# A change to a kernel

A Trainium2 kernel in raw Bass. Each change is traced through the code before it is run; then its result is given, and at the end why.

## The inputs

From the reference program:

~~~python
kernel_name = 'mk_gps_d1_gnn_r8_e12f5e'
~~~

The reference program's inputs, by name, type and shape:

~~~text
x: float32 [1250, 512]
src: int32 [41250]
dst: int32 [41250]
L0_gnn_W_self: float32 [512, 512]
L0_gnn_W_neigh: float32 [512, 512]
L0_gnn_b: float32 [512]
L0_mix_W_qkv: float32 [1536, 512]
L0_mix_b_qkv: float32 [1536]
L0_mix_W_out: float32 [512, 512]
L0_mix_b_out: float32 [512]
L0_ffn_router_w1: float32 [128, 512]
L0_ffn_router_b1: float32 [128]
L0_ffn_router_w2: float32 [8, 128]
L0_ffn_router_b2: float32 [8]
L0_ffn_norm_s_w: float32 [512]
L0_ffn_norm_s_b: float32 [512]
L0_ffn_norm_t_w: float32 [512]
L0_ffn_norm_t_b: float32 [512]
L0_ffn_sp_in_w: float32 [4, 1536, 512]
L0_ffn_sp_in_b: float32 [4, 1536]
L0_ffn_sp_out_w: float32 [4, 512, 512]
L0_ffn_sp_out_b: float32 [4, 512]
L0_ffn_tq_w: float32 [4, 512, 512]
L0_ffn_tq_b: float32 [4, 512]
L0_ffn_tk_w: float32 [4, 512, 512]
L0_ffn_tk_b: float32 [4, 512]
L0_ffn_tv_w: float32 [4, 512, 512]
L0_ffn_tv_b: float32 [4, 512]
L0_ffn_tp_w: float32 [4, 512, 512]
L0_ffn_tp_b: float32 [4, 512]
L0_ffn_cross_in_w: float32 [1536, 512]
L0_ffn_cross_in_b: float32 [1536]
L0_ffn_cross_out_w: float32 [512, 512]
L0_ffn_cross_out_b: float32 [512]
L0_ffn_norm_mlp_w: float32 [512]
L0_ffn_norm_mlp_b: float32 [512]
L0_ffn_mlp_w1: float32 [2048, 512]
L0_ffn_mlp_b1: float32 [2048]
L0_ffn_mlp_w2: float32 [512, 2048]
L0_ffn_mlp_b2: float32 [512]
~~~

## The kernel

This version passes the check below. Parts that the changes do not touch are left out, as marked.

~~~python
import numpy as np
from contextlib import ExitStack
import concourse.bass as bass
from concourse import mybir
F32 = mybir.dt.float32
F32R = mybir.dt.float32r
F16 = mybir.dt.float16
BF16 = mybir.dt.bfloat16
I32 = mybir.dt.int32
ACT = mybir.ActivationFunctionType
ALU = mybir.AluOpType
AX = mybir.AxisListType
NODES, D, HEADS, EXPERTS = 1250, 512, 8, 4
HD = D // HEADS
SCALE = HD ** -0.5
TOK = 125
NT = NODES // TOK
FB = D // 128
NP = 418
TP = 3 * NP
# ... lines 21 to 34 left out
V_GNN, V_MIX, V_MIXO = 0, 4, 16
# ... lines 36 to 40 left out
MLP_BLOCKS = [(kind, i, r) for kind, i in MLP_ORDER for r in range(4)]
# ... lines 42 to 46 left out
ROW = 64
TB = [(0, 4), (4, 4), (8, 2)]
GROUPS = [(0, 500), (500, 500), (1000, 250)]
# ... lines 50 to 53 left out
def side_order():
    keys = lambda i: [("k", i, p) for p in range(3)]
    turns = lambda i: [("kt", i, b) for b in range(3)]
    rows = lambda kind, *ts: [(kind, t) for t in ts]
    sums = lambda t: [("g", t, x) for x in range(3)]
    order = rows("v", 1, 2, 3) + keys(1) + rows("v", 4, 5) + turns(0) + rows("v", 6, 7, 8, 9) + [("c", 0)] + rows("y", 0)
# ... lines 60 to 68 left out
def side_plan():
    plan = [[[], [], []] for _ in range(NW)]
    least, placed, spent, waiting = {("kt", 0): 2, ("c", 0): 3}, {}, 0.0, side_order()
    for w in range(NW):
        for slot in range(3):
            while waiting:
                task = waiting[0]
                first = rows_known(task[1]) if task[0] == "g" else least.get(task[:2], 0)
# ... lines 77 to 87 left out
SIDE_NO = {task: x + 1 for x, task in enumerate(t for t in SIDE_BEFORE + side_order() if t[0] != "g")}
SIDE_TASKS = {x: task for task, x in SIDE_NO.items()}
KEY_MAX = {(SIDE_AT["k", i, 2] + 2 if i else 0): i for i in range(FB)}
KEY_RECIP = {(SIDE_AT["k", i, 2] + 4 if i else 2): i for i in range(FB)}
LOW_PART = {x: SIDE_AT["m", x] + 1 for x in range(FB)}
SUM_IN = {t: SIDE_AT["g", t, 2] + 1 for t in range(NT - 1)}
# ... lines 94 to 101 stand in the diff
STEP_NO = {s: g for g, s in enumerate(STEP)}
# ... lines 103 to 120 stand in the diff
def first_use(n, h, b):
    t0, nt = TB[b]
# ... lines 123 to 143 stand in the diff
            due["V", n, p] = gf - 6 - 3 * (2 - p)
        for _, _, h, b in value_turns(n):
            due["T", n, h, b] = first_use(n, h, b) - 2
    for x in range(FB + 1):
        due["F", x] = FIRST[2, 0] + 2 * x
    return due
DUE = due_dates()
def allowed(task, at):
# ... lines 152 to 158 left out
    if kind == "Q":
        x = 5 * n + rest[0]
        free = LAST[(x - 3) // 5, (x - 3) % 5] - 1 if x >= 3 else 0
# ... lines 162 to 166 left out
    if kind == "T":
        h, b = rest
        order = value_turns(n)
        before = order[:order.index(task)][-1:]
        return max([later(("V", n, 2), 2), last_use(n - 1, h, b) + 1] + [later(x, 0) for x in before])
    return max(FIRST[1, 2] + 4, later(("F", n - 1), 3) if n else 0)
def plan_steps():
    side, at, linear_at = [[] for _ in STEP], {}, -9
    tasks = [("F", x) for x in range(FB + 1)]
# ... lines 176 to 179 left out
    opened = {task for n in OPENING for task in OPENING[n]}
    for n in OPENING:
        for task in OPENING[n]:
            at[task] = FIRST[n, 0] - 3
    left = sorted((task for task in tasks if task not in opened), key=lambda task: DUE[task])
    credit = 0.0
    for g, (n, _, _, _) in enumerate(STEP):
        if g in (0, FIRST[8, 0]):
# ... lines 188 to 194 stand in the diff
                if n < 8 and (task[1] >= 8 and task[0] != "F"):
# ... lines 196 to 216 stand in the diff
        if task[0] == "T":
            assert g < first_use(*task[1:]), task
        if task[0] == "R":
            assert g <= FIRST[task[1], task[2]] - LEAD - 1, task
    return side, at
SIDE, AT = plan_steps()
def pool_plan():
    wanted = []
    for n in range(1, PASSES):
        if n == 8:
# ... lines 227 to 236 stand in the diff
    wanted += [(AT["Q", 11, 4] + 1, ("w", "out_c", j)) for j in range(FB)]
    tasks, free = [[] for _ in STEP], 0
    for least, task in sorted(wanted, key=lambda x: x[0]):
        g = max(least, free)
        tasks[g].append(task)
        free = g + 2
        if task[0] == "w" and task[1] in "kvq":
            assert g < AT[task[1].upper(), task[2], 0], task
# ... lines 245 to 247 left out
def block_order():
    order = [("mk", 0)] + [("mv", j) for j in range(FB)] + [("mk", j) for j in range(1, FB)]
# ... lines 250 to 252 left out
ORDER = block_order()
NO = {name: k for k, name in enumerate(ORDER)}
W_MLP = len(ORDER)
def load_order():
    at = {name: g for g, name in WEIGHTS_AT}
    events = []
    for k, name in enumerate(ORDER):
        if k < NO["k", 0]:
            continue
        before = ORDER[k - 3]
# ... lines 263 to 270 left out
def tensor_steps():
    steps = []
    for first, end in ((0, FIRST[8, 0]), (FIRST[8, 0], len(STEP))):
        if first:
            steps += [("J", 0), ("J", 1)]
        opened = OPENING[STEP[first][0]]
        steps += opened[:-TURNS_BEHIND] + [("S", first + x) for x in range(LEAD)] + opened[-TURNS_BEHIND:]
        for g in range(first, end):
            if g + LEAD < end:
                steps.append(("S", g + LEAD))
            steps += SIDE[g] + [("P", g)]
    return steps
STEPS = tensor_steps()
def unit_of(g):
# ... lines 285 to 307 stand in the diff
            held[b] = entry
    return banks, before
BANKS, BEFORE = bank_plan()
TURN_NO = {task: x + 1 for x, task in enumerate(t for t in STEPS if t[0] == "T")}
MAX_NO = {task: x + 1 for x, task in enumerate(t for t in STEPS if t[0] == "M")}
def build(nc, A, out):
    ctx = ExitStack()
    with ctx:
# ... lines 316 to 318 left out
        def sb(name, shape, dt, pos=None):
            pos = place["end"] if pos is None else pos
            size = 2 if dt in (F16, BF16) else 4
            for s in shape[1:]:
                size *= s
            place["end"] = pos + -(-size // 64) * 64
            assert place["end"] <= nc.sbuf_usable_end, name
            return nc.alloc_sbuf_tensor_at(name, shape, dt, offset=pos)
        ident = sb("ident", [128, 128], F32)
        identb = sb("identb", [128, 128], BF16)
        identb_half = sb("identb_half", [128, 128], BF16)
        causal_mask = sb("causal_mask", [128, 3 * TOK], BF16)
        mask_half = sb("mask_half", [128, 3 * TOK], BF16)
# ... lines 332 to 347 left out
        feat = sb("feat", [128, FB, TP], F32)
# ... lines 349 to 422 left out
        k_both = [sb("k_both_a", [128, 2, TP], F32R, work_at), sb("k_both_b", [128, 2, TP], F32R)]
        k_rest = [sb(f"k_rest_{x}", [128, 2, TP], F32R) for x in "ab"]
        q_both = [sb(f"q_both_{x}", [128, QR, 2 * TOK], F32R) for x in "ab"]
# ... lines 426 to 434 stand in the diff
        mask_turned = sb("mask_turned", [128, 3 * TOK], BF16)
        wo_hi = sb("wo_hi", [128, FB, D], F32R, xb_at)
        wo_lo = sb("wo_lo", [128, FB, D], F32R)
# ... lines 438 to 440 left out
        assert place["end"] <= feat_at
# ... lines 442 to 467 left out
        ps = ctx.enter_context(nc.psum_tensor("ps", [128, 8, 512], F32))
# ... lines 469 to 525 left out
        s_k_hi = sem("s_k_hi")
        s_k_both = sem("s_k_both")
        s_k_lo = sem("s_k_lo")
        s_q = sem("s_q")
        s_q_hi = sem("s_q_hi")
        s_q_both = sem("s_q_both")
        s_q_lo = sem("s_q_lo")
# ... lines 533 to 543 left out
        s_max = sem("s_max")
        s_max_part = sem("s_max_part")
# ... lines 546 to 549 left out
        s_exp = sem("s_exp")
        s_pv = sem("s_pv")
        s_share = sem("s_share")
# ... lines 553 to 588 left out
        BIAS = [(sp_vecs, 0), (tp_vecs, 0), (vecs, V_CIN)]
        def side_bank(task):
            return SIDE_BANK + SIDE_NO[task] % SIDE_BANKS
        def sum_bank(t):
            return 6 if t < 4 else 2 + 2 * (t % 3)
        def plane_of(n):
            if n < 4:
# ... lines 596 to 602 stand in the diff
        def ring(n, i):
            return (5 * n + i) % QR
        block = ctx.enter_context(nc.Block())
        @block.sync
        def _(sp):
# ... lines 608 to 613 left out
            def weights(k, source, slot=None):
                slot = k % 3 if slot is None else slot
                if not (isinstance(k, int) and k < 3):
                    sp.wait_ge(s_w_split, k - 2)
                sp.dma_start(w_raw[:, slot, :], source).then_inc(s_w_raw[slot], 16)
# ... lines 619 to 647 left out
            first = [e_sp * 16, e_tp * 16, 0]
# ... lines 649 to 711 left out
        def _(pool):
# ... lines 713 to 729 left out
            def split_to(k, slot, count, hi, lo):
# ... lines 731 to 735 left out
                pool.tensor_tensor(lo, w_raw[:, slot, :], f32(hi), ALU.subtract).then_inc(s_w_split, 1)
# ... lines 737 to 755 left out
            def split_next(role, n):
                k = NO[role, n]
                slot_left(role, n)
                slot = k % 3 if role == "mk" else OUT_SLOT[n] if role == "out_t" else ROLE_SLOT[role]
# ... lines 760 to 772 left out
            pool.tensor_tensor(row_mix[32:33, :], sum_row[32:33, :], f32(row_mix[32:33, :]), ALU.subtract).then_inc(s_row_mix, 1)
            for t in range(NT):
                pool.wait_ge(s_side_out, SIDE_NO["r", t])
                pool.wait_ge(s_ld_xp[t % 2], 16 * (t // 2 + 1))
                pool.tensor_tensor(kept[:, t, :], kept[:, t, :], x_part[:, t % 2, :], ALU.add).then_inc(s_kept, 1)
            pool.wait_ge(s_x1, NT)
            pool.memset(mean_col[:, :], 1.0 / NODES).then_inc(s_const, 1)
# ... lines 780 to 790 left out
            def split_plane(n, p):
                pool.wait_ge(s_o, 10 * (n + 1))
                if n == 0:
                    pool.wait_ge(s_fold, FB + 1)
                    for x in range(2):
# ... lines 796 to 803 stand in the diff
                hi, lo = plane_of(n)
                done = 6 * (n if n < 8 else n - 1) + 2 * p
                pool.tensor_copy(hi[:, cols], feat[:, n % 4, cols]).then_inc(s_plane, 1)
                pool.wait_ge(s_plane, done + 1)
                pool.tensor_tensor(lo[:, cols], feat[:, n % 4, cols], f32(hi[:, cols]), ALU.subtract).then_inc(s_plane, 1)
            for role in "kqv":
                split_next(role, 0)
# ... lines 811 to 817 left out
            pool.memset(f32(q_row[1][0:64, :, :]), 0.0).then_inc(s_clear, 1)
# ... lines 819 to 843 left out
            for t in range(NT):
                pool.tensor_tensor(tok_z[:, t, :], tok_z[:, t, :], bias_out[:, :], ALU.add).then_inc(s_resid, 1)
            def split_mlp(n):
                kind, i, r = MLP_BLOCKS[n]
# ... lines 848 to 884 left out
        def _(act):
# ... lines 886 to 908 left out
            def side_out(task):
# ... lines 910 to 912 left out
                if what == "k":
# ... lines 914 to 916 left out
                    ins = act.activation(mix_k[:, i % 2, NP * p:NP * p + cols], ps[:, bank, 0:cols], ACT.Identity,
                                         bias=vecs[:, V_MIX + i:V_MIX + i + 1])
# ... lines 919 to 924 left out
                if what == "c":
                    i = at[0]
                    act.wait_ge(s_krecip, i + 1)
                    for h in range(2):
                        rows = slice(64 * h, 64 * h + 64)
# ... lines 930 to 948 left out
            act.activation(small[:, 6:7], small[:, 5:6], ACT.Copy).then_inc(s_win_free, 2)
# ... lines 950 to 971 left out
            act.activation(small[:, 4:5], ps[:, 5, 8:9], ACT.Gelu, bias=vecs[:, V_R1:V_R1 + 1]).then_inc(s_route_act, 1)
# ... lines 973 to 976 left out
            HALF = [slice(0, 64), slice(64, 128)]
            def key_hi(n, p):
                bias, b0 = BIAS[n // 4]
                col, bank = b0 + n % 4, BANKS["K", n, p][0]
                cols = slice(NP * p, NP * p + NP)
# ... lines 982 to 995 stand in the diff
                    return cq_bias, FB + n % 4
                bias, b0 = BIAS[n // 4]
                return bias, b0 + n % 4 + 4
            def query_hi(n, i):
                x = 5 * n + i
                (bias, col), bank = query_bias(n), BANKS["Q", n, i][0]
                act.wait_ge(s_q, x + 1)
                if x >= QR:
                    act.wait_ge(s_score, LAST[(x - QR) // 5, (x - QR) % 5] + 1)
                if n == 8 and i == 0:
                    act.wait_ge(s_fold_bias, 2)
                for h, r in enumerate(HALF):
                    ins = act.activation(q_both[h][r, ring(n, i), :], ps[r, bank, 0:2 * TOK], ACT.Identity, bias=bias[r, col:col + 1])
                ins.then_inc(s_q_hi, 1)
            def query_copy(n, i):
                (bias, col), bank = query_bias(n), BANKS["Q", n, i][0]
                if n == 0 and i == 0:
                    act.wait_ge(s_clear, 3)
                for h, r in enumerate(HALF):
                    ins = act.activation(q_row[h][r, ring(n, i), :], ps[r, bank, 0:2 * TOK], ACT.Identity, bias=bias[r, col:col + 1])
                ins.then_inc(s_q_both, 1)
            def value_feat(n, p):
                bias, b0 = BIAS[n // 4]
                col, cols = b0 + 8 + n % 4, min(NP, NODES - NP * p)
                act.wait_ge(s_v, 3 * n + p + 1)
                if 4 <= n < 8:
                    act.wait_ge(s_plane, 6 * (n - 3))
                act.activation(feat[:, n % 4, NP * p:NP * p + cols], ps[:, BANKS["V", n, p][0], 0:cols], ACT.Identity,
                               bias=bias[:, col:col + 1]).then_inc(s_v_feat, 1)
# ... lines 1025 to 1030 left out
            def value_hi(n, h, b):
# ... lines 1032 to 1038 left out
                act.activation(v_ones[:, t0:t0 + nt, h, 0:64], ps[0:TOK, BANKS[task][0], 0:nt * 64].rearrange("p (t d) -> p t d", d=64),
                               ACT.Copy).then_inc(s_turn_in, 1)
            def fold_copy(x):
                act.wait_ge(s_fold, x + 1)
                if x >= 2:
                    act.wait_ge(s_fold_st[x % 2], 16)
                act.activation(fold_out[:, x % 2, :], ps[:, BANKS["F", x][0], :], ACT.Copy).then_inc(s_fold_act, 1)
            def exponent(g):
# ... lines 1047 to 1053 stand in the diff
                    key_hi(*at)
                if what == "Q":
                    query_hi(*at)
                if what == "V":
                    value_feat(*at)
                if what == "R":
# ... lines 1060 to 1073 left out
            for first, end in ((0, FIRST[8, 0]), (FIRST[8, 0], len(STEP))):
                if first:
                    act.wait_ge(s_o, 80)
                    act.wait_ge(s_score, FIRST[8, 0])
                    for p in range(3):
                        cols = slice(NP * p, NP * p + NP)
                        act.activation(plane_of(7)[0][:, cols], feat[:, 3, cols], ACT.Copy).then_inc(s_last_hi, 1)
                    for j in range(FB - 1):
                        act.wait_ge(s_pj_add, j + 1)
                        act.activation(xa_hi[:, j, :], feat[:, j, :], ACT.Copy).then_inc(s_pj_a, 1)
                    for p in range(3):
                        cols = slice(NP * p, NP * p + NP)
                        act.wait_ge(s_pj_add, FB + p)
                        act.activation(xa_hi[:, 3, cols], feat[:, 3, cols], ACT.Copy).then_inc(s_pj_a, 1)
                n = STEP[first][0]
                for p in range(3):
                    key_hi(n, p)
                query_hi(n, 0)
                key_copy(n, 0)
                key_copy(n, 1)
                value_feat(n, 0)
                key_copy(n, 2)
                query_copy(n, 0)
                value_feat(n, 1)
                value_feat(n, 2)
                query_hi(n, 1)
                row_in(n, 0)
                query_copy(n, 1)
                for x in range(LEAD):
                    exponent(first + x)
                for _, _, h, b in value_turns(n):
# ... lines 1105 to 1117 left out
            for p in range(3):
                act.activation(oc_hi[:, 3, NP * p:NP * p + NP], feat[:, 3, NP * p:NP * p + NP], ACT.Copy).then_inc(s_oc_hi, 1)
# ... lines 1120 to 1123 left out
            def bends(b):
                nt = TB[b][1]
                for f in range(FB):
# ... lines 1127 to 1130 left out
                    act.activation(bend[:, m % 4, 0:nt * TOK], ps[:, 4 + m % 2, 0:nt * TOK], ACT.Identity,
                                   scale=vecs[:, V_MW + f:V_MW + f + 1], bias=vecs[:, V_MB + f:V_MB + f + 1])\
# ... lines 1133 to 1139 left out
            for q in range(4 * MLPQ):
# ... lines 1141 to 1143 left out
                act.activation(flat(mlp_tmp[:, q % 2, :]), wide(3 * (q % 2)), ACT.Gelu,
                               bias=vecs[:, V_M1 + q:V_M1 + q + 1]).then_inc(s_gelu, 1)
        @block.vector
        def _(dve):
# ... lines 1148 to 1153 left out
            dve.tensor_copy(identb[:, :], ident[:, :]).then_inc(s_constv, 1)
            dve.wait_ge(s_const, 4)
            for half in range(2):
                s, o = slice(ROW * half, ROW * half + ROW), slice(ROW * (1 - half), ROW * (1 - half) + ROW)
                dve.tensor_copy(identb_half[s, :], ident[o, :]).then_inc(s_constv, 1)
# ... lines 1159 to 1346 left out
            dve.tensor_tensor(route[:, 0:8], ps[0:1, 5, 16:24], router_b2[:, :], ALU.add).then_inc(s_route, 1)
            dve.wait_ge(s_route, 2)
            dve.tensor_reduce(route[:, 8:9], route[:, 0:8], AX.X, ALU.max, negate=True).then_inc(s_route, 1)
            dve.wait_ge(s_route_act, 2)
            dve.reciprocal(route[:, 10:11], route[:, 9:10]).then_inc(s_route, 1)
# ... lines 1352 to 1368 left out
            dve.tensor_scalar(route_i[:, :], route[:, 56:58], 100.0, None, ALU.add).then_inc(s_route, 1)
# ... lines 1370 to 1372 left out
            dve.wait_ge(s_bo, 1)
            dve.tensor_tensor(bo_parts[:, :, 1], sp_vecs[:, 12:16], f32(bo_parts[:, :, 0]), ALU.subtract).then_inc(s_bo, 1)
            HALF = [slice(0, 64), slice(64, 128)]
            def key_lo(n, p):
                bias, b0 = BIAS[n // 4]
                col, bank = b0 + n % 4, BANKS["K", n, p][0]
                cols = slice(NP * p, NP * p + NP)
                dve.wait_ge(s_k_both, 3 * n + p + 1)
                if n == 0:
# ... lines 1382 to 1388 stand in the diff
                bias, col = (cq_bias, FB + n % 4) if n >= 8 else (bias, b0 + n % 4 + 4)
                bank = BANKS["Q", n, i][0]
                dve.wait_ge(s_q_both, 5 * n + i + 1)
                for h, r in enumerate(HALF):
                    ins = dve.scalar_tensor_tensor(q_both[h][HALF[1 - h], ring(n, i), :], ps[r, bank, 0:2 * TOK], bias[r, col:col + 1],
                                                   f32(q_both[h][r, ring(n, i), :]), ALU.add, ALU.subtract)
                ins.then_inc(s_q_lo, 1)
            def fold_bias():
                dve.wait_ge(s_fold, FB + 1)
                dve.tensor_reduce(cq_bias[:, 0:FB], ps[:, BANKS["F", FB][0], 0:2 * FB].rearrange("p (j x) -> p j x", x=2),
                                  AX.X, ALU.add).then_inc(s_fold_bias, 1)
                dve.wait_ge(s_fold_bias, 1)
# ... lines 1401 to 1411 stand in the diff
                    else:
                        dve.wait_ge(s_clear, 4)
                    dve.wait_ge(s_max_part, MAX_NO["M", n, i, y, j])
                    dve.tensor_reduce(max_col[:, ring(n, i), :, 0:33:32], part[:, :, :, 0:count], AX.X, ALU.max)\
                        .then_inc(s_max_col, 1)
            def unit_out(g):
# ... lines 1418 to 1426 stand in the diff
                at = slice(NP * cols[0], NP * cols[1])
                pieces = lambda ap: ap.rearrange("p (a n) -> p a n", n=NP)
                dve.wait_ge(s_pj, j + 1)
                dve.scalar_tensor_tensor(pieces(feat[:, j, at]), ps[:, banks, 0:NP], tp_vecs[:, 12 + j:13 + j],
                                         pieces(f32(xa_hi[:, j, at])), ALU.add, ALU.add).then_inc(s_pj_sum, 1)
                dve.wait_ge(s_pj_sum, done + 1)
                dve.tensor_tensor(feat[:, j, at], feat[:, j, at], f32(xa_lo[:, j, at]), ALU.add).then_inc(s_pj_add, 1)
            def project_lo(j, cols, done):
                at = slice(NP * cols[0], NP * cols[1])
                dve.wait_ge(s_pj_a, done + 1)
                dve.tensor_tensor(xa_lo[:, j, at], feat[:, j, at], f32(xa_hi[:, j, at]), ALU.subtract).then_inc(s_pj_lo, 1)
            def last_out(task):
                what, *at = task
                if what == "K":
                    key_lo(*at)
                if what == "Q":
                    query_lo(*at)
                if what == "F" and at[0] == FB:
                    fold_bias()
# ... lines 1446 to 1448 left out
            for first, end in ((0, FIRST[8, 0]), (FIRST[8, 0], len(STEP))):
                if first:
                    for p in range(3):
                        cols = slice(NP * p, NP * p + NP)
                        hi, lo = plane_of(7)
                        dve.wait_ge(s_last_hi, p + 1)
                        dve.tensor_tensor(lo[:, cols], feat[:, 3, cols], f32(hi[:, cols]), ALU.subtract).then_inc(s_last_lo, 1)
# ... lines 1456 to 1465 left out
                    project_lo(3, (1, 2), 4)
                    project_lo(3, (2, 3), 5)
                    dve.memset(f32(k_rest[0][64:128, 0, :]), 1.0)
# ... lines 1469 to 1495 stand in the diff
                dve.wait_ge(s_oc_hi, p + 1)
                cols = slice(NP * p, NP * p + NP)
                dve.tensor_tensor(oc_lo[:, 3, cols], feat[:, 3, cols], f32(oc_hi[:, 3, cols]), ALU.subtract).then_inc(s_oc_lo, 1)
            dve.memset(f32(h2_hi[:, :, NODES:TP]), 0.0)
            dve.memset(f32(h2_lo[:, :, NODES:TP]), 0.0)
            def summed(t):
                dve.wait_ge(s_proj, t + 1)
                dve.wait_ge(s_resid, t + 1)
                dve.tensor_tensor(tok_x[:, t, :], ps[0:TOK, 6 + t % 2, :], tok_z[:, t, :], ALU.add).then_inc(s_sum, 1)
# ... lines 1505 to 1508 left out
            def spread(b):
# ... lines 1510 to 1515 left out
                dve.tensor_scalar(end_r[:, 0, t0:t0 + nt], end_mv[:, t0:t0 + nt, 1], EPS, None, ALU.add).then_inc(s_end, 1)
            def scaled(b):
# ... lines 1518 to 1520 left out
                dve.reciprocal(q, r).then_inc(s_end, 1)
# ... lines 1522 to 1526 left out
                dve.tensor_scalar(h, h, -0.5, 1.5, ALU.mult, ALU.add).then_inc(s_end, 1)
# ... lines 1528 to 1530 left out
                for t in range(t0, t0 + nt):
                    dve.tensor_scalar(tok_z[:, t, :], tok_x[:, t, :], end_mv[:, t, 0:1], end_r[:, 1, t:t + 1],
                                      ALU.subtract, ALU.mult).then_inc(s_z, 1)
# ... lines 1534 to 1577 left out
        def _(pe):
# ... lines 1579 to 1748 left out
            def left(banks_of):
                for entry in BEFORE[banks_of]:
# ... lines 1751 to 1757 left out
                    if what == "Q":
                        pe.wait_ge(s_q_lo, 5 * at[0] + at[1] + 1)
                    if what == "V":
                        pe.wait_ge(s_v_feat, 3 * at[0] + at[1] + 1)
                    if what == "M":
                        pe.wait_ge(s_max_part, MAX_NO[entry])
                    if what == "R":
                        pe.wait_ge(s_max_in, 5 * at[0] + at[1] + 1)
                    if what == "T":
                        pe.wait_ge(s_turn_in, TURN_NO[entry])
# ... lines 1768 to 1773 left out
            def linear(role, n, x_hi, x_lo, bank, first, width):
                pe.wait_ge(s_w_split, NO[role, n] + 1)
# ... lines 1776 to 1780 left out
            def keys(n, p):
# ... lines 1782 to 1788 left out
                linear("k", n, xa_hi, xa_lo, BANKS["K", n, p][0], NP * p, NP).then_inc(s_k, 1)
            def queries(n, i):
# ... lines 1791 to 1794 left out
                linear("q", n, hi, lo, BANKS["Q", n, i][0], 2 * TOK * i, 2 * TOK).then_inc(s_q, 1)
            def value_linear(n, p):
                left(("V", n, p))
                linear("v", n, xa_hi, xa_lo, BANKS["V", n, p][0], NP * p, NP).then_inc(s_v, 1)
            def fold(x):
# ... lines 1800 to 1809 left out
                else:
                    for j in range(FB):
                        for m in range(FB):
                            for y, w in enumerate((wq_hi, wq_lo)):
                                ins = pe.matmul(ps[:, bank, 2 * j:2 * j + 2], w[:, m, 128 * j:128 * j + 128], bo_parts[:, m, :],
# ... lines 1815 to 1836 stand in the diff
                left(("R", n, i))
                pe.wait_ge(s_max_col, 5 * n + i + 1)
                for y in range(2):
                    ins = pe.transpose(ps[0:33, bank, TOK * y:TOK * y + TOK], max_col[:, ring(n, i), y, :], ident[0:TOK, 0:TOK])
                ins.then_inc(s_max_row, 1)
            def value_turn(n, h, b):
                t0, nt = TB[b]
                bank, r = BANKS["T", n, h, b][0], slice(64 * h, 64 * h + 64)
                left(("T", n, h, b))
                pe.wait_ge(s_v_feat, 3 * n + 3)
                for t in range(nt):
                    ins = pe.transpose(ps[0:TOK, bank, 64 * t:64 * t + 64], feat[r, n % 4, TOK * (t0 + t):TOK * (t0 + t + 1)], ident[r, r])
                ins.then_inc(s_turn, 1)
            def score(g):
                n, i, h, b = STEP[g]
                left(("S", g))
                if h == 0 and b == 0:
                    pe.wait_ge(s_max_in, 5 * n + i + 1)
                    pe.wait_ge(s_q_lo, 5 * n + i + 1)
                    if i == 0:
                        pe.wait_ge(s_k_lo, 3 * n + 3)
                if g == FIRST[4, 0]:
                    pe.wait_ge(s_turned, 2)
# ... lines 1860 to 1866 stand in the diff
                                  skip_group_check=True)
                    ins = pe.matmul(to, k_rest[h][rest, n % 2, tile], q_row[h][rest, ring(n, i), :], start=False, stop=True)
# ... lines 1869 to 1875 stand in the diff
                    if first_use(n, h, z) == g or z == 1 and first_use(n, h, 1) == g:
                        pe.wait_ge(s_turn_in, TURN_NO["T", n, h, z])
                for x in range(2):
                    kt, cols, last = 2 * b + x, slice(2 * TOK * x, 2 * TOK * (x + 1)), b == blocks_in(n, i) - 1 and x == 1
                    ins = pe.matmul(ps[:, bank, 0:2 * TOK], v_ones[:, kt, h, :], p_raw[:, g % PR, cols], start=(b == 0 and x == 0), stop=last)
                ins.then_inc(s_pv, 1)
            def project(j, cs):
                slot = OUT_SLOT[j]
# ... lines 1884 to 1938 left out
            def turn(b):
# ... lines 1940 to 2020 left out
    rows = lambda w: np.ascontiguousarray(w).reshape(-1, 128, D)
# ... lines 2022 to 2057 left out
~~~

## The check

Each version is built for the chip and then run in the instruction-level simulator with its race detector on. The run must end, and the outputs must be finite and agree with the reference within bounds. A version can fail by a data race, a semaphore race, a deadlock, NaN or inf, wrong values, a read of memory that it has not written, or a refusal by the build. The simulator fills memory that was never written with NaN and refuses most reads of bytes that still belong to an earlier tile.

## Change 1, to the kernel above

~~~diff
--- before.py
+++ after.py
@@ -94,8 +94,9 @@
 ROW_IN = {t: max(SUM_IN[t] + 1, SIDE_AT["r", t] + 3) for t in range(NT - 1)}
 CAUSAL = [False, True, False]
 QR = 3
-LEAD = 2
-PR = 4
+LEAD = 1
+PR = 3
+SIDE_BANKS_AT = 4
 def blocks_in(n, i):
     return i + 1 if CAUSAL[n // 4] else 5
 STEP = [(n, i, h, b) for n in range(PASSES) for i in range(5) for h in range(2) for b in range(blocks_in(n, i))]
@@ -103,18 +104,8 @@
 FIRST = {(n, i): STEP_NO[n, i, 0, 0] for n in range(PASSES) for i in range(5)}
 FIRST[PASSES, 0] = len(STEP)
 LAST = {(n, i): STEP_NO[n, i, 1, blocks_in(n, i) - 1] for n in range(PASSES) for i in range(5)}
-def key_pieces(n, i):
-    width = 2 * TOK * (i + 1) if CAUSAL[n // 4] else NODES
-    count = -(-width // 512)
-    if count == 3:
-        sizes = [416, 418, 416]
-    elif count == 2:
-        sizes = [width // 2 // 2 * 2, width - width // 2 // 2 * 2]
-    else:
-        sizes = [width]
-    return [(sum(sizes[:j]), sizes[j]) for j in range(count)]
 def maxima(n, i):
-    return [("M", n, i, y, j) for y in range(2) for j in range(len(key_pieces(n, i)))]
+    return [("M", n, i, y, j) for y in range(2) for j in range(blocks_in(n, i))]
 def last_use(n, h, b):
     t0, nt = TB[b]
     return max(STEP_NO[n, i, h, x] for i in range(5) for x in range(blocks_in(n, i)) if t0 <= 2 * x + 1 and 2 * x < t0 + nt)
@@ -123,21 +114,22 @@
     return min(STEP_NO[n, i, h, x] for i in range(5) for x in range(blocks_in(n, i)) if t0 <= 2 * x + 1 and 2 * x < t0 + nt)
 def value_turns(n):
     return [("T", n, h, b) for b in range(3) for h in range(2)] if CAUSAL[n // 4] else [("T", n, h, b) for h in range(2) for b in range(3)]
-OPENING = {n: [("K", n, 0), ("K", n, 1), ("K", n, 2), ("Q", n, 0), maxima(n, 0)[0], ("V", n, 0)] + maxima(n, 0)[1:3] + [("V", n, 1)]
-           + maxima(n, 0)[3:5] + [("V", n, 2), maxima(n, 0)[5], ("Q", n, 1), ("R", n, 0)] + value_turns(n) for n in (0, 8)}
+OPENING = {n: [("K", n, 0), ("K", n, 1), ("K", n, 2), ("Q", n, 0)] + maxima(n, 0)[0:2] + [("V", n, 0)] + maxima(n, 0)[2:4] + [("V", n, 1)]
+           + maxima(n, 0)[4:6] + [("V", n, 2)] + maxima(n, 0)[6:8] + [("Q", n, 1)] + maxima(n, 0)[8:] + [("R", n, 0)] + value_turns(n)
+           for n in (0, 8)}
 TURNS_BEHIND = 6
-OPEN_BANK = {("K", 0): 7, ("K", 1): 0, ("K", 2): 1, ("Q", 0): 2, ("V", 0): 3, ("V", 1): 4, ("V", 2): 7, ("Q", 1): 0}
-COST = {"K": 2.3, "V": 2.3, "Q": 1.4, "M": 0.3, "R": 0.2, "T": 0.3, "F": 3.0}
+OPEN_BANK = {("K", 0): 3, ("K", 1): 0, ("K", 2): 1, ("Q", 0): 2, ("V", 0): 3, ("V", 1): 0, ("V", 2): 1, ("Q", 1): 2}
+COST = {"K": 2.3, "V": 2.3, "Q": 1.4, "M": 0.24, "R": 0.2, "T": 0.3, "F": 3.0}
 LINEAR = "KVQF"
 def due_dates():
     due = {}
     for n in range(PASSES):
         for i in range(5):
             gf, tasks = FIRST[n, i], maxima(n, i)
-            due["R", n, i] = gf - 5
+            due["R", n, i] = gf - 4
             for x, task in enumerate(tasks):
-                due[task] = gf - 6 - (len(tasks) - 1 - x)
-            due["Q", n, i] = gf - 8 - len(tasks)
+                due[task] = gf - 5 - 2 * (len(tasks) - 1 - x) // 3
+            due["Q", n, i] = gf - 8 - 2 * len(tasks) // 3
         gf, start = FIRST[n, 0], due["Q", n, 0]
         for p in range(3):
             due["K", n, p] = start - 1 - 4 * (2 - p)
@@ -188,7 +180,7 @@
             credit = 0.0
         near = [COST[task[0]] for task in left if DUE[task] < FIRST[n + 1, 0] + 4 or task[0] == "F" and n == 1]
         credit = min(credit + 1.05 * sum(near) / (FIRST[n + 1, 0] - g), 2.4)
-        used = set()
+        used = []
         while True:
             found = None
             for task in left:
@@ -196,21 +188,20 @@
                     continue
                 if credit < 0.25 and DUE[task] > g + 1:
                     continue
-                if task[0] in LINEAR and (g < linear_at + 2 or "L" in used) or task[0] in used and not (task[0] == "M" and DUE[task] < g):
+                if task[0] in LINEAR and g < linear_at + 2 or used.count(task[0]) >= (2 if task[0] == "M" else 1):
                     continue
                 if allowed(task, at) <= g:
                     found = task
                     break
-            if found is None:
+            if found is None or len(used) == 3:
                 break
             left.remove(found)
             side[g].append(found)
             at[found] = g
             credit -= COST[found[0]]
-            used.add(found[0])
+            used.append(found[0])
             if found[0] in LINEAR:
                 linear_at = g
-                used.add("L")
         side[g].sort(key=lambda task: task[0] == "T")
     assert not left, left[:5]
     for task, g in at.items():
@@ -227,10 +218,10 @@
             continue
         for role, kind, end in (("k", "K", 2), ("v", "V", 2), ("q", "Q", 4)):
             free, need = max(FIRST[8, 0] if n > 8 else 0, AT[kind, n - 1, end] + 1), AT[kind, n, 0]
-            wanted.append((max(free, need - 12), ("w", role, n)))
+            wanted.append((max(free, need - 22), ("w", role, n)))
     wanted += [(FIRST[1, 0] + 1, ("w", "fold", j)) for j in range(2 * FB)]
     folded = AT["F", FB] + 8
-    for n, start in ((0, folded), (1, folded), (2, FIRST[3, 1]), (3, FIRST[4, 2]), (4, FIRST[7, 0] + 2), (5, FIRST[7, 0] + 2), (6, AT[maxima(7, 4)[-1]] + 1),
+    for n, start in ((0, folded), (1, folded), (2, FIRST[3, 1]), (3, FIRST[4, 2]), (4, FIRST[7, 0] + 2), (5, FIRST[7, 0] + 2), (6, FIRST[7, 0] + 6),
                      (8, FIRST[11, 0] + 4), (9, FIRST[11, 0] + 4), (10, FIRST[11, 2])):
         wanted += [(start, ("plane", n, p)) for p in range(3)]
     wanted += [(max(AT["V", 7, 2], AT["K", 7, 2], AT["Q", 7, 4]) + 1, ("w", "out_t", j)) for j in range(3)]
@@ -285,23 +276,24 @@
     n, i, h, _ = STEP[g]
     return 10 * n + 2 * i + h
 def bank_plan():
-    held, banks, before, turn = {}, {}, {}, 0
-    opened = {task for n in OPENING for task in OPENING[n]}
+    held, banks, before, slot = {}, {}, {}, 0
+    opened, order, at = {task for n in OPENING for task in OPENING[n]}, {}, {}
     for entry in STEPS:
         kind = entry[0]
         if kind == "S":
-            use = [entry[1] % 3]
+            use = [entry[1] % 2]
         elif kind == "P":
-            use = [3 + unit_of(entry[1]) % 2] if STEP[entry[1]][3] == 0 else []
+            use = [2 + unit_of(entry[1]) % 2] if STEP[entry[1]][3] == 0 else []
+            slot = entry[1] + 1
         elif kind == "J":
             use = list(range(3 * entry[1], 3 * entry[1] + 3))
-        elif kind in LINEAR:
-            use = [OPEN_BANK[kind, entry[2]] if entry in opened else 7]
-        elif kind == "M":
-            use = [5, 6]
+        elif entry in opened and kind in LINEAR:
+            use = [OPEN_BANK[kind, entry[2]]]
         else:
-            use = [5 + turn % 2]
-            turn += 1
+            free = [x for x in range(SIDE_BANKS_AT, 8) if not (held.get(x, "-")[0] in "KQF" and at[held[x]] > slot - 2)]
+            use = [min(free, key=lambda x: order.get(x, -1))]
+            order[use[0]] = len(banks)
+        at[entry] = slot
         banks[entry] = use
         before[entry] = list(dict.fromkeys(held[b] for b in use if b in held))
         for b in use:
@@ -426,9 +418,9 @@
         q_row = [sb(f"q_row_{x}", [128, QR, 2 * TOK], F32R) for x in "ab"]
         v_ones = sb("v_ones", [TOK, NT, 2, 128], F32)
         p_raw = sb("p_raw", [TOK, PR, 4 * TOK], F32)
-        k_plain = sb("k_plain", [128, 2, TP], F32R)
+        o_plane = sb("o_plane", [128, 2, TP], F32R)
         share = sb("share", [64, 2, 2 * TOK], F32)
-        max_part = sb("max_part", [TOK, QR, 2, 2, 3], F32)
+        max_part = sb("max_part", [TOK, QR, 2, 2, 5], F32)
         max_col = sb("max_col", [TOK, QR, 2, 33], F32)
         bo_parts = sb("bo_parts", [128, FB, 2], F32R)
         cq_bias = sb("cq_bias", [128, 2 * FB], F32)
@@ -596,7 +588,7 @@
                 return xb_hi[:, n, :], xb_lo[:, n, :]
             if n < 8:
                 return [(k_both[0][:, 0, :], k_both[1][:, 0, :]), (k_rest[0][:, 0, :], k_rest[1][:, 0, :]),
-                        (k_plain[:, 0, :], k_plain[:, 1, :]), (k_both[0][:, 1, :], k_both[1][:, 1, :])][n - 4]
+                        (o_plane[:, 0, :], o_plane[:, 1, :]), (k_both[0][:, 1, :], k_both[1][:, 1, :])][n - 4]
             return oc_hi[:, n - 8, :], oc_lo[:, n - 8, :]
         ROLE_SLOT = {"k": 0, "v": 1, "q": 2}
         OUT_SLOT = [1, 0, 2, 1]
@@ -796,8 +788,6 @@
                         pool.wait_ge(s_fold_st[x], 32)
                 if n in (4, 5):
                     pool.wait_ge(s_score, FIRST[7, 0])
-                if n == 6:
-                    pool.wait_ge(s_max, max(MAX_NO[task] for task in MAX_NO if task[1] == 7))
                 if n == 8:
                     pool.wait_ge(s_v, 36)
                 cols = slice(NP * p, NP * p + NP)
@@ -982,14 +972,15 @@
                 act.wait_ge(s_k, 3 * n + p + 1)
                 if n >= 2:
                     act.wait_ge(s_score, FIRST[n - 1, 0])
-                act.activation(k_plain[:, n % 2, cols], ps[:, bank, 0:NP], ACT.Identity, bias=bias[:, col:col + 1]).then_inc(s_k_hi, 1)
+                for h, r in enumerate(HALF):
+                    ins = act.activation(k_both[h][r, n % 2, cols], ps[r, bank, 0:NP], ACT.Identity, bias=bias[r, col:col + 1])
+                ins.then_inc(s_k_hi, 1)
             def key_copy(n, p):
                 bias, b0 = BIAS[n // 4]
                 col, bank = b0 + n % 4, BANKS["K", n, p][0]
                 cols = slice(NP * p, NP * p + NP)
                 for h, r in enumerate(HALF):
-                    for to in HALF:
-                        ins = act.activation(k_both[h][to, n % 2, cols], ps[r, bank, 0:NP], ACT.Identity, bias=bias[r, col:col + 1])
+                    ins = act.activation(k_both[h][HALF[1 - h], n % 2, cols], ps[r, bank, 0:NP], ACT.Identity, bias=bias[r, col:col + 1])
                 ins.then_inc(s_k_both, 1)
             def query_bias(n):
                 if n >= 8:
@@ -1047,7 +1038,7 @@
                 act.wait_ge(s_score, g + 1)
                 if g >= PR:
                     act.wait_ge(s_pv, g - PR + 1)
-                act.activation(p_raw[:, g % PR, :], ps[0:TOK, g % 3, 0:4 * TOK], ACT.Exp, scale=SCALE).then_inc(s_exp, 1)
+                act.activation(p_raw[:, g % PR, :], ps[0:TOK, g % 2, 0:4 * TOK], ACT.Exp, scale=SCALE).then_inc(s_exp, 1)
             def first_out(task):
                 what, *at = task
                 if what == "K":
@@ -1382,7 +1373,7 @@
                     dve.wait_ge(s_clear, 2)
                 for h, r in enumerate(HALF):
                     ins = dve.scalar_tensor_tensor(k_rest[h][r, n % 2, cols], ps[r, bank, 0:NP], bias[r, col:col + 1],
-                                                   f32(k_plain[r, n % 2, cols]), ALU.add, ALU.subtract)
+                                                   f32(k_both[h][r, n % 2, cols]), ALU.add, ALU.subtract)
                 ins.then_inc(s_k_lo, 1)
             def query_lo(n, i):
                 bias, b0 = BIAS[n // 4]
@@ -1401,11 +1392,12 @@
                 dve.tensor_tensor(cq_bias[:, FB:2 * FB], cq_bias[:, 0:FB], vecs[:, V_CIN + 4:V_CIN + 8], ALU.add)\
                     .then_inc(s_fold_bias, 1)
             def maximum(n, i, y, j):
-                first, w = key_pieces(n, i)[j]
+                bank = BANKS["M", n, i, y, j][0]
                 part = max_part[:, ring(n, i), :, :, :]
                 dve.wait_ge(s_max, MAX_NO["M", n, i, y, j])
-                dve.tensor_reduce(part[:, y, :, j], ps[0:TOK, 5:7, 0:w], AX.X, ALU.max).then_inc(s_max_part, 1)
-                count = len(key_pieces(n, i))
+                dve.tensor_reduce(part[:, y, :, j], ps[0:TOK, bank, 0:4 * TOK].rearrange("p (h k) -> p h k", h=2), AX.X, ALU.max)\
+                    .then_inc(s_max_part, 1)
+                count = blocks_in(n, i)
                 if y == 1 and j == count - 1:
                     if 5 * n + i >= QR:
                         dve.wait_ge(s_max_row, 5 * n + i - QR + 1)
@@ -1418,9 +1410,9 @@
                 n, i, h, _ = STEP[g]
                 u = unit_of(g)
                 dve.wait_ge(s_pv, g + 1)
-                dve.reciprocal(share[:, u % 2, :], ps[64:128, 3 + u % 2, 0:2 * TOK]).then_inc(s_share, 1)
+                dve.reciprocal(share[:, u % 2, :], ps[64:128, 2 + u % 2, 0:2 * TOK]).then_inc(s_share, 1)
                 dve.wait_ge(s_share, u + 1)
-                dve.tensor_tensor(feat[HALF[h], n % 4, 2 * TOK * i:2 * TOK * (i + 1)], ps[0:64, 3 + u % 2, 0:2 * TOK], share[:, u % 2, :],
+                dve.tensor_tensor(feat[HALF[h], n % 4, 2 * TOK * i:2 * TOK * (i + 1)], ps[0:64, 2 + u % 2, 0:2 * TOK], share[:, u % 2, :],
                                   ALU.mult).then_inc(s_o, 1)
             def project(j, cols, done):
                 banks = slice(3 * (j % 2) + cols[0], 3 * (j % 2) + cols[1])
@@ -1469,27 +1461,20 @@
                     dve.memset(f32(k_rest[1][0:64, 0, :]), 1.0)
                 n = STEP[first][0]
                 largest = maxima(n, 0)
-                maximum(*largest[0][1:])
-                key_lo(n, 0)
-                maximum(*largest[1][1:])
-                key_lo(n, 1)
-                maximum(*largest[2][1:])
-                key_lo(n, 2)
-                maximum(*largest[3][1:])
-                query_lo(n, 0)
-                maximum(*largest[4][1:])
-                maximum(*largest[5][1:])
-                query_lo(n, 1)
+                for x, low in enumerate(((key_lo, 0), (key_lo, 1), (key_lo, 2), (query_lo, 0), (query_lo, 1))):
+                    maximum(*largest[2 * x][1:])
+                    maximum(*largest[2 * x + 1][1:])
+                    low[0](n, low[1])
                 for g in range(first, end):
+                    if g > first + 1:
+                        for task in SIDE[g - 2]:
+                            last_out(task)
                     for what, *at in SIDE[g]:
                         if what == "M":
                             maximum(*at)
                     if g > first and ends(g - 1):
                         unit_out(g - 1)
-                    if g > first:
-                        for task in SIDE[g - 1]:
-                            last_out(task)
-                for task in SIDE[end - 1]:
+                for task in SIDE[end - 2] + SIDE[end - 1]:
                     last_out(task)
                 unit_out(end - 1)
             for p in range(3):
@@ -1815,22 +1800,17 @@
                                                 start=(m == 0 and y == 0), stop=(m == FB - 1 and y == 1))
                 ins.then_inc(s_fold, 1)
             def maximum(n, i, y, j):
-                first, w = key_pieces(n, i)[j]
-                tile = slice(TOK * y, TOK * y + TOK)
-                rows = [slice(ROW * h, ROW * h + ROW) for h in range(2)]
-                masked = CAUSAL[n // 4] and j == len(key_pieces(n, i)) - 1
+                bank, tile, keys = BANKS["M", n, i, y, j][0], slice(TOK * y, TOK * y + TOK), slice(2 * TOK * j, 2 * TOK * (j + 1))
+                masked = CAUSAL[n // 4] and j == i
                 left(("M", n, i, y, j))
                 pe.wait_ge(s_q_hi, 5 * n + i + 1)
                 pe.wait_ge(s_k_hi, 3 * n + 3)
-                for h, r in enumerate(rows):
-                    ins = pe.matmul(ps[0:TOK, 5 + h, 0:w], q_both[h][r, ring(n, i), tile], k_plain[r, n % 2, first:first + w],
-                                    start=True, stop=True)
-                if masked:
-                    off = TOK * (1 - y)
-                    for z, (one, mask) in enumerate(((identb, causal_mask), (identb_half, mask_half))):
-                        for h, r in enumerate(rows):
-                            ins = pe.matmul(ps[0:TOK, 5 + h, w - 2 * TOK:w], one[r, 0:TOK], mask[r, off:off + 2 * TOK],
-                                            start=False, stop=z == 1, skip_group_check=True)
+                for h in range(2):
+                    r, to = slice(ROW * h, ROW * h + ROW), ps[0:TOK, bank, 2 * TOK * h:2 * TOK * (h + 1)]
+                    ins = pe.matmul(to, q_both[h][r, ring(n, i), tile], k_both[h][r, n % 2, keys], start=True, stop=not masked)
+                    if masked:
+                        ins = pe.matmul(to, identb[0:TOK, 0:TOK], causal_mask[0:TOK, TOK * (1 - y):TOK * (3 - y)], start=False, stop=True,
+                                        skip_group_check=True)
                 ins.then_inc(s_max, 1)
             def max_rows(n, i):
                 bank = BANKS["R", n, i][0]
@@ -1860,7 +1840,7 @@
                 rest = slice(0, 65) if h == 0 else slice(0, 128)
                 for x in range(2):
                     tile = slice((2 * b + x) * TOK, (2 * b + x + 1) * TOK)
-                    to = ps[0:TOK, g % 3, 2 * TOK * x:2 * TOK * (x + 1)]
+                    to = ps[0:TOK, g % 2, 2 * TOK * x:2 * TOK * (x + 1)]
                     pe.matmul(to, k_both[h][:, n % 2, tile], q_both[h][:, ring(n, i), :], start=True, stop=False)
                     if CAUSAL[n // 4] and b == i:
                         pe.matmul(to, identb[0:TOK, 0:TOK], mask_turned[0:TOK, TOK * (1 - x):TOK * (3 - x)], start=False, stop=False,
@@ -1869,7 +1849,7 @@
                 ins.then_inc(s_score, 1)
             def product(g):
                 n, i, h, b = STEP[g]
-                bank = 3 + unit_of(g) % 2
+                bank = 2 + unit_of(g) % 2
                 pe.wait_ge(s_exp, g + 1)
                 left(("P", g))
                 for z in range(3):
~~~

### Trace

1. The hunks in order.
 - `LEAD` 2→1, `PR` 4→3, new `SIDE_BANKS_AT = 4`.
 - `key_pieces` removed; `maxima` has one entry per (y, key block).
 - `OPENING`, `OPEN_BANK`, costs and due dates altered.
 - `plan_steps`: `used` becomes a list, at most three tasks a slot.
 - `pool_plan`: earlier weight requests, plane 6 at `FIRST[7, 0] + 6`.
 - `bank_plan`: scores in banks 0-1, products in 2-3, side work in 4-7.
 - `k_plain` becomes `o_plane`; `max_part` last dim 3→5.
 - `plane_of(6)` uses `o_plane`; its wait on `s_max` goes.
 - ACT `key_hi`/`key_copy` each write half of `k_both`; `exponent` reads `g % 2`.
 - DVE `key_lo` reads `k_both`; `maximum` reads one bank; `unit_out` reads 2-3; side outputs lag two slots.
 - PE `maximum` writes both heads to one bank; `score` and `product` change banks.

2. Does a score overwrite a bank before its exponent is read? At g=0 the loop issues S(1) to bank 1, then P(0). At g=1, S(2) takes bank 0, whose holder is S(0); P(0) already waited `s_exp >= 1`. At g=9, S(10) takes bank 0 after P(8) waited `s_exp >= 9`. At the end no S follows. `PR=3`: exponent 3 writes slot 0 after `s_pv >= 1`, exponent 10 writes slot 1 after `s_pv >= 8`. These orders hold.

3. Can the opening lock up? Banks: K0=3, K1=0, K2=1, Q0=2, V0=3, V1=0, V2=1, Q1=2. PE runs M0, M1 and then V0, which needs `key_lo(n,0)`; DVE runs maxima 0, 1 and then `key_lo 0`, with ACT's `key_copy 0` already issued. V1 needs `key_lo 1`, after M2, M3. V2 needs `key_lo 2`; ACT issues `key_copy 2` after `value_feat 0`, which is available. Q1 needs `query_lo 0`, after M6, M7 and `query_copy 0`. M8, M9 feed R; DVE finishes M9 before `query_lo 1`. Ten maxima exist for n=0 and n=8, both noncausal, so indices 0-9 are complete. No cycle.

4. Does the two-slot lag lock the side banks? The planner excludes a bank whose K, Q or F holder has `at > slot - 2`. At slot 10, a K from slot 8 may be replaced; DVE iteration 10 first runs `last_out(SIDE[8])`, then the maxima of slot 10. A K from slot 9 is excluded. The tail handles `SIDE[end - 2] + SIDE[end - 1]`, and iterations from first+2 cover the earlier ones. The printed order agrees; part of ACT's loop is left out.

5. Are all `k_both` bytes written before use? For h=0 `key_hi` writes rows 0:64 and `key_copy` rows 64:128; for h=1 the reverse. Maximum reads only `k_both[h][r]` after `s_k_hi >= 3*n+3`. Score reads all rows after `s_k_lo`, whose producer waited `s_k_both`. For n=2, `s_score >= FIRST[1, 0]` closes pass 0's slot 0; n=11 waits for `FIRST[10, 0]` and closes slot 1 of pass 9. No unwritten bytes.

6. Does plane 6 need the removed `s_max` wait? The old wait protected keys in `k_plain`. `o_plane` has no key writer or maximum reader, so that WAR disappears. Plane 4 still waits for `FIRST[7, 0]` before taking `k_both` slot 0; pass 7 uses slot 1. At pass 8 the J matmuls precede K on PE, and `key_hi` waits on `s_k`. Closed.

7. Shapes and space: `[TOK, QR, 2, 2, 5]` takes 240 bytes, 256 padded, against 192. `p_raw` falls by 2000 bytes. DVE reduces 500 columns viewed as `[125, 2, 250]` to `[125, 2]`; count is 5 noncausally and i+1 causally. Block 4 ends at key 1250, inside TP=1254. PSUM use is 2000 bytes, inside 2048.

8. Are the two writes in PE `maximum` allowed to share a bank? For M(0,0,0,0), the first side bank chosen is 4. At h=0, `r` is 0:64 and `to` is `ps[0:125, 4, 0:250]`. At h=1, `r` is 64:128 and `to` is `ps[0:125, 4, 250:500]`. The operands start at partitions 0 and 64, so the matmuls occupy different row tiles while writing all four output quadrants of one bank. Nothing stands between them when `masked` is false: only the second result increments `s_max`.

9. Does queue order close step 8? The Trainium skill's tensor engine page says matmuls on distinct row groups run concurrently, starting about 4 ns apart. Its PSUM page says different row tiles may not access one bank at once, software must synchronise them, and disjoint columns still collide. Order of start and end therefore does not separate the write streams. The removed code used `5 + h`, giving each row tile its own bank, and split even the mask into matching halves.

10. Other trips: M(0,2,1,4) repeats the same pair with keys 1000:1250; the last pass, n=11, i=4, y=1, j=4, does so too. Causal diagonal blocks put a K=125 mask matmul between the heads, but off-diagonal blocks do not. In those masked blocks h=0 starts and accumulates its own columns before h=1 clears bits, so that clearing does not spoil the accumulation values of h=0. `value_turn` writes one row tile per call and rotates banks.

11. Weighing: banks, semaphores, key halves, plane 6 and reductions close. A remaining fault is the unsynchronised pair of row-tile writes in `maximum`, met at the first opening maximum. Arithmetic would be right if they were serialised. The forecast is a PSUM bank conflict, with real doubt over whether the detector models row tiles.

Verdict before the run: it fails with a data race (chance of passing: 46 in 100).

### Result

The version failed with a data race.

~~~text
PsumBankConflict: PSUM bank conflict (core 0): PE WRITE(ps) and the earlier PE WRITE(ps) both use PSUM bank 4, partitions 0-31, and nothing orders them: the earlier instruction is PE instruction #1639 and engine PE is only synchronized with PE instructions through #1638. PSUM collision: two Tensor Engine matmuls from different row tiles (stationary operands at SBUF partitions 0 and 64, tiling mode 64x128) write the same PSUM bank quadrant (partitions 0-124 and 0-124) without ordering. The PE array runs different row tiles of one tiling mode concurrently; on trn2 this is NRT error 1004 (PSUM_COLLISION) at 4 or more fp32 columns per matmul and silently wrong sums at 1-2 columns.
Prior Instruction I-20671 :  PE Matmult wait:S[s_k_hi]>=3 out=[dt.float32@ps_set+2048:[[4096, 125], [1, 250]]] in=[dt.float32r@k_both_a_132_set:[[2508, 64], [1, 250]], dt.float32r@q_both_a_136_set:[[750, 64], [1, 125]]] start_tensor_calc=True stop_tensor_calc=True tile_size=(64, 128) tile_position=(0, 0) 
Current Instruction I-20672 :  PE Matmult out=[dt.float32@ps_set+2298:[[4096, 125], [1, 250]]] in=[dt.float32r@k_both_b_133_set+160512:[[2508, 64], [1, 250]], dt.float32r@q_both_b_137_set+48000:[[750, 64], [1, 125]]] start_tensor_calc=True stop_tensor_calc=True tile_size=(64, 128) tile_position=(64, 0)  update:S[s_max]++1
~~~

## Why change 1 failed

Another version passed the same check. Against the failing version (the hunks that bear on the fault; 7 others are left out):

~~~diff
--- before.py
+++ after.py
@@ -1461,20 +1460,24 @@
                     dve.memset(f32(k_rest[1][0:64, 0, :]), 1.0)
                 n = STEP[first][0]
                 largest = maxima(n, 0)
-                for x, low in enumerate(((key_lo, 0), (key_lo, 1), (key_lo, 2), (query_lo, 0), (query_lo, 1))):
-                    maximum(*largest[2 * x][1:])
-                    maximum(*largest[2 * x + 1][1:])
-                    low[0](n, low[1])
+                for p in range(3):
+                    key_lo(n, p)
+                query_lo(n, 0)
+                for task in largest[:8]:
+                    maximum(*task[1:])
+                query_lo(n, 1)
+                for task in largest[8:]:
+                    maximum(*task[1:])
                 for g in range(first, end):
-                    if g > first + 1:
-                        for task in SIDE[g - 2]:
+                    if g > first:
+                        for task in SIDE[g - 1]:
                             last_out(task)
                     for what, *at in SIDE[g]:
                         if what == "M":
                             maximum(*at)
                     if g > first and ends(g - 1):
                         unit_out(g - 1)
-                for task in SIDE[end - 2] + SIDE[end - 1]:
+                for task in SIDE[end - 1]:
                     last_out(task)
                 unit_out(end - 1)
             for p in range(3):
@@ -1803,14 +1806,13 @@
                 bank, tile, keys = BANKS["M", n, i, y, j][0], slice(TOK * y, TOK * y + TOK), slice(2 * TOK * j, 2 * TOK * (j + 1))
                 masked = CAUSAL[n // 4] and j == i
                 left(("M", n, i, y, j))
-                pe.wait_ge(s_q_hi, 5 * n + i + 1)
-                pe.wait_ge(s_k_hi, 3 * n + 3)
+                pe.wait_ge(s_q_lo, 5 * n + i + 1)
+                pe.wait_ge(s_k_both, 3 * n + 3)
                 for h in range(2):
-                    r, to = slice(ROW * h, ROW * h + ROW), ps[0:TOK, bank, 2 * TOK * h:2 * TOK * (h + 1)]
-                    ins = pe.matmul(to, q_both[h][r, ring(n, i), tile], k_both[h][r, n % 2, keys], start=True, stop=not masked)
+                    to = ps[0:TOK, bank, 2 * TOK * h:2 * TOK * (h + 1)]
+                    ins = pe.matmul(to, q_both[h][:, ring(n, i), tile], k_both[h][:, n % 2, keys], start=True, stop=not masked)
                     if masked:
-                        ins = pe.matmul(to, identb[0:TOK, 0:TOK], causal_mask[0:TOK, TOK * (1 - y):TOK * (3 - y)], start=False, stop=True,
-                                        skip_group_check=True)
+                        ins = pe.matmul(to, identb[0:TOK, 0:TOK], causal_mask[0:TOK, TOK * (1 - y):TOK * (3 - y)], start=False, stop=True)
                 ins.then_inc(s_max, 1)
             def max_rows(n, i):
                 bank = BANKS["R", n, i][0]
~~~

In PE `maximum` both heads write the one bank taken from `BANKS["M", n, i, y, j][0]`. For h=0 the operands are rows 0:64 and the output is `ps[0:TOK, bank, 0:250]`; for h=1 they are rows 64:128 and columns 250:500. The message shows offsets 2048 = 4 × 512 and 2298 = 2048 + 250, both in bank 4, with `tile_position` (0, 0) and (64, 0). The second matmul has no wait, so PE is synchronized only through #1638 when #1639 is still open.

The deciding rule is on the Trainium skill's PSUM page and in the message: different row tiles may not write one bank quadrant at once. Disjoint columns do not help, and queue order does not separate them. The kernel before the change had the same 64-row pairs, but `5 + h` gave each its own bank.

The repair reads `q_both[h][:, ...]` and `k_both[h][:, ...]`. All 128 rows make one row tile, so the hazard is cured, not hidden. The other halves hold the query remainder and the key copy, hence the new waits on `s_q_lo` and `s_k_both`, and DVE running `query_lo(n, 0)` before the first maxima.

A chip would be harmed: the page measured error 1004 at four or more fp32 columns, and each write here has 250.

The trace in hindsight. Step 8 decided it, with the exact pair, bank 4 and column ranges; step 9 supplied the rule that queue order does not close it. The result settles the doubt in step 11: the detector does model row tiles. Steps 3 and 4 leaned partly on left-out lines, the body of `left` and ACT's loop; for this version the opening and two-slot lag are not shown sound by the run, since it stopped at the conflict.

To carry over. When a change moves two partial-row matmuls into one PSUM bank, compare the start partitions of their operands as well as their output columns: different row tiles of one tiling mode that write the same bank quadrant need separate banks or quadrants, a move to one row tile, or a real ordering between the writes.
